# A change to a kernel

A Trainium2 kernel in raw Bass. Each change is traced through the code before it is run; then its result is given, and at the end why.

## The inputs

From the reference program:

~~~python
kernel_name = 'mk_seq_postln_d2_jaxref_r4_781a82'
~~~

The reference program's inputs, by name, type and shape:

~~~text
L0_attn_x: float32 [8, 512, 256]
L0_attn_in_proj_w: float32 [1024, 256]
L0_attn_conv_w: float32 [512, 1, 4]
L0_attn_conv_b: float32 [512]
L0_attn_x_proj_w: float32 [257, 512]
L0_attn_dt_proj_w: float32 [512, 1]
L0_attn_dt_proj_b: float32 [512]
L0_attn_A_log: float32 [1, 128]
L0_attn_norm_w: float32 [512]
L0_attn_out_proj_w: float32 [256, 512]
L0_ffn_w1_w: float32 [1024, 256]
L0_ffn_w1_s: float32 [1024]
L0_ffn_w2_w: float32 [1024, 256]
L0_ffn_w2_s: float32 [1024]
L0_ffn_h1_w: float32 [1024, 1024]
L0_ffn_h1_s: float32 [1024]
L0_ffn_h2_w: float32 [1024, 1024]
L0_ffn_h2_s: float32 [1024]
L0_ffn_w3_w: float32 [256, 1024]
L0_ffn_w3_s: float32 [256]
L1_attn_w_qkv: float32 [768, 256]
L1_attn_w_swiglu: float32 [512, 256]
L1_attn_w_out: float32 [256, 256]
L1_ffn_gate_w: float32 [256, 8]
L1_ffn_fc_w: float32 [8, 256, 1024]
L1_ffn_proj_w: float32 [8, 1024, 256]
~~~

## The kernel

This version passes the check below. Parts that the changes do not touch are left out, as marked.

~~~python
from contextlib import ExitStack
import concourse.bass as bass
from concourse import mybir
import numpy as np
F32 = mybir.dt.float32
BF16 = mybir.dt.bfloat16
U32 = mybir.dt.uint32
ALU = mybir.AluOpType
ACT = mybir.ActivationFunctionType
P = 128
BATCH, SEQ, DIM = 8, 512, 256
INNER = 512
STATE = 128
TAPS = 4
HID = 1024
EXPERTS = 8
TT = SEQ // P
KD = DIM // P
KI = INNER // P
KH = HID // P
PARTS = 3
BLK = 32
BANK = 512
LN_EPS = 1e-5
RMS_EPS = 1.1920929e-07
FIRST = 1
def hold(eng, passed):
    eng.sem_inc(passed, 1)
def project_phase(nc, bank, d):
    with ExitStack() as ctx:
        def sb(name, shape, dt=F32):
            return ctx.enter_context(nc.sbuf_tensor(name, shape, dt))
        counts = []
        def sem(name):
            counts.append(ctx.enter_context(nc.semaphore(name)))
            return counts[-1]
        def dma_sem(name):
            return ctx.enter_context(nc.semaphore(name))
# ... lines 39 to 88 left out
        def _(sp):
            for q in counts:
                sp.sem_inc(q, FIRST)
            for dst, src in ((wx, "wxT"), (wbc, "wbcT"), (cw, "conv_w"), (cb, "conv_b"),
                             (dtw, "dt_w"), (dtb, "dt_b"), (ident, "ident")):
                sp.dma_start(dst[:], d[src]).then_inc(w_in, 16)
            with sp.Fori(0, BATCH // 2) as pair:
                for h in range(2):
                    s = pair * 2 + h
                    for c in range(2):
                        sp.wait_ge(bc_cp, FIRST + s * 2 + c + 1)
                        sp.dma_start(d["BC"][s * 2 + c], bc[:, c]).then_inc(bc_out, 16)
                    for i in range(TT):
                        n = s * TT + i
                        sp.wait_ge(hi_ok, FIRST + n * 2 + 2)
                        sp.wait_ge(mid_ok, FIRST + n * 2 + 2)
                        sp.wait_ge(lo_ok, FIRST + n * 2 + 2)
                        for v in range(2):
                            for c in range(PARTS):
                                sp.dma_start(d["STEP"][v, c, n],
                                             part[:, i % 2, v, c]).then_inc(part_out, 16)
                        if i == 0:
                            sp.wait_ge(bc_out, 16 * 2 * (s + 1))
                            sp.sem_inc(bc_free, 1)
                        sp.wait_ge(part_out, 16 * 2 * PARTS * (n + 1))
                        sp.sem_inc(part_free, 1)
        @block.gpsimd
        def _(pool):
            with pool.Fori(0, BATCH // 2) as pair:
                for h in range(2):
                    s = pair * 2 + h
                    pool.wait_ge(xi_ps, FIRST + s * KI)
                    pool.dma_start(xT[:, h], d["xT"][s]).then_inc(x_in, 16)
        @block.tensor
        def _(pe):
            pe.wait_ge(w_in, 16 * 7)
            with pe.Fori(0, BATCH // 2) as pair:
                for h in range(2):
                    s = pair * 2 + h
                    pe.wait_ge(x_in, 16 * (s + 1))
                    pe.wait_ge(val_ok, FIRST + s * 2 * TT)
                    for e in range(KI):
                        for k in range(KD):
                            mm = pe.matmul(bank[:, e], wx[:, k, e * P:(e + 1) * P], xT[:, h, k],
                                           start=(k == 0), stop=(k == KD - 1))
                        mm.then_inc(xi_ps, 1)
                    pe.wait_ge(xc_ok, FIRST + (s + 1) * KI)
                    pe.wait_ge(bc_cp, FIRST + s * 2)
                    for c in range(2):
                        for k in range(KI):
                            mm = pe.matmul(bank[:, 4 + c], wbc[:, k, 1 + c * STATE:1 + (c + 1) * STATE],
                                           xc[:, k], start=(k == 0), stop=(k == KI - 1))
                        mm.then_inc(bc_ps, 1)
                    pe.wait_ge(r_cp, FIRST + s)
                    for i in range(TT):
                        for k in range(KI):
                            mm = pe.matmul(bank[:, 6, i:i + 1], xc[:, k, i * P:(i + 1) * P], wbc[:, k, 0:1],
                                           start=(k == 0), stop=(k == KI - 1))
                    mm.then_inc(r_ps, 1)
                    pe.wait_ge(xi_cp, FIRST + (s + 1) * KI)
                    for i in range(TT):
                        for k in range(KI):
                            mm = pe.transpose(bank[:, i, k * P:(k + 1) * P], xc[:, k, i * P:(i + 1) * P],
                                              ident[:])
                        mm.then_inc(u_ps, 1)
        @block.scalar
        def _(act):
            with act.Fori(0, BATCH // 2) as pair:
                for h in range(2):
                    s = pair * 2 + h
                    act.wait_ge(pad0, FIRST + 1)
                    act.wait_ge(tap, FIRST + s * KI * TAPS)
                    for e in range(KI):
                        act.wait_ge(xi_ps, FIRST + s * KI + e + 1)
                        act.activation(xpad[:, e, TAPS - 1:], bank[:, e], ACT.Copy).then_inc(xi_cp, 1)
                    act.wait_ge(u_ps, FIRST + s * TT)
                    for e in range(KI):
                        act.wait_ge(tap, FIRST + (s * KI + e + 1) * TAPS)
                        act.activation(xc[:, e], conv[:, e], ACT.Silu).then_inc(xc_ok, 1)
                    act.wait_ge(bc_free, FIRST + s)
                    for c in range(2):
                        act.wait_ge(bc_ps, FIRST + s * 2 + c + 1)
                        act.activation(bc[:, c], bank[:, 4 + c], ACT.Copy).then_inc(bc_cp, 1)
                    for i in range(TT):
                        n, j = s * TT + i, i % 2
                        act.wait_ge(pre_ok, FIRST + n + 1)
                        act.activation(mag[:, j], pre[:, j], ACT.Abs).then_inc(abs_ok, 1)
                        act.wait_ge(abs_ok, FIRST + n + 1)
                        act.activation(mag[:, j], mag[:, j], ACT.Exp, scale=-1.0).then_inc(exp_ok, 1)
                        act.wait_ge(one_ok, FIRST + n + 1)
                        act.activation(lnw[:, j], one[:, j], ACT.Ln).then_inc(ln_ok, 1)
                        act.wait_ge(part_free, FIRST + n)
                        for v in range(2):
                            act.wait_ge(val_ok, FIRST + n * 2 + v + 1)
                            act.activation(part[:, j, v, 0], val[:, j, v], ACT.Copy).then_inc(hi_ok, 1)
                        for v in range(2):
                            act.wait_ge(rest_ok, FIRST + n * 2 + v + 1)
                            act.activation(part[:, j, v, 1], rest[:, j, v], ACT.Copy).then_inc(mid_ok, 1)
        @block.vector
        def _(dve):
            dve.memset(xpad[:, :, 0:TAPS - 1], 0.0).then_inc(pad0, 1)
            dve.wait_ge(w_in, 16 * 7)
            dve.wait_ge(pad0, FIRST + 1)
            with dve.Fori(0, BATCH // 2) as pair:
                for h in range(2):
                    s = pair * 2 + h
                    dve.wait_ge(xc_ok, FIRST + s * KI)
                    for e in range(KI):
                        dve.wait_ge(xi_cp, FIRST + s * KI + e + 1)
                        for t in range(TAPS):
                            at = (s * KI + e) * TAPS + t
                            if t == 0:
                                dve.tensor_scalar(conv[:, e], xpad[:, e, 0:SEQ], cw[:, e, 0:1], cb[:, e:e + 1],
                                                  ALU.mult, ALU.add).then_inc(tap, 1)
                            else:
                                dve.wait_ge(tap, FIRST + at)
                                dve.scalar_tensor_tensor(out=conv[:, e], in0=xpad[:, e, t:t + SEQ],
                                                         scalar=cw[:, e, t:t + 1], in1=conv[:, e],
                                                         op0=ALU.mult, op1=ALU.add).then_inc(tap, 1)
                    dve.wait_ge(r_ps, FIRST + s + 1)
                    dve.tensor_copy(r[:, :], bank[:, 6, 0:TT]).then_inc(r_cp, 1)
                    dve.wait_ge(r_cp, FIRST + s + 1)
                    for i in range(TT):
                        n, j = s * TT + i, i % 2
                        dve.scalar_tensor_tensor(out=pre[:, j], in0=dtw[:], scalar=r[:, i:i + 1], in1=dtb[:],
                                                 op0=ALU.mult, op1=ALU.add).then_inc(pre_ok, 1)
                        dve.wait_ge(exp_ok, FIRST + n + 1)
                        dve.tensor_scalar(one[:, j], mag[:, j], 1.0, None, ALU.add).then_inc(one_ok, 1)
                        dve.wait_ge(one_ok, FIRST + n + 1)
                        dve.wait_ge(ln_ok, FIRST + n + 1)
                        dve.scalar_tensor_tensor(out=mag[:, j], in0=one[:, j], scalar=-1.0, in1=mag[:, j],
                                                 op0=ALU.add, op1=ALU.subtract).then_inc(err_ok, 1)
                        dve.wait_ge(err_ok, FIRST + n + 1)
                        dve.tensor_tensor(lnw[:, j], lnw[:, j], mag[:, j], ALU.subtract).then_inc(log_ok, 1)
                        dve.wait_ge(log_ok, FIRST + n + 1)
                        dve.wait_ge(hi_ok, FIRST + n * 2)
                        dve.scalar_tensor_tensor(out=val[:, j, 0], in0=pre[:, j], scalar=0.0, in1=lnw[:, j],
                                                 op0=ALU.max, op1=ALU.add).then_inc(val_ok, 1)
                        dve.wait_ge(val_ok, FIRST + n * 2 + 1)
                        dve.wait_ge(u_ps, FIRST + n + 1)
                        dve.tensor_tensor(val[:, j, 1], val[:, j, 0], bank[:, i], ALU.mult).then_inc(val_ok, 1)
                        for v in range(2):
                            dve.wait_ge(hi_ok, FIRST + n * 2 + v + 1)
                            dve.wait_ge(val_ok, FIRST + n * 2 + v + 1)
                            dve.tensor_tensor(rest[:, j, v], val[:, j, v], part[:, j, v, 0],
                                              ALU.subtract).then_inc(rest_ok, 1)
                        for v in range(2):
                            dve.wait_ge(mid_ok, FIRST + n * 2 + v + 1)
                            dve.wait_ge(rest_ok, FIRST + n * 2 + v + 1)
                            dve.tensor_tensor(part[:, j, v, 2], rest[:, j, v], part[:, j, v, 1],
                                              ALU.subtract).then_inc(lo_ok, 1)
PAIRS = BATCH // 2
GROUP = 4
ROUND = 2 * BLK
UNITS = 2 * BLK
POOL_COLS = 320
DT_BANKS, V_BANKS = 2, 4
A_SLOTS = 4
H_SLOTS = 2 * 2 * GROUP
CREDIT = 2 * UNITS
def scan_phase(nc, bank, d):
    with ExitStack() as ctx:
        def sb(name, shape, dt=F32):
            return ctx.enter_context(nc.sbuf_tensor(name, shape, dt))
        def sem(name):
            return ctx.enter_context(nc.semaphore(name))
        pick = sb("s_pick", [P, BLK, P], BF16)
        a_log = sb("s_a_log", [P, 1])
        a_neg = sb("s_a_neg", [P, 2])
        step = sb("s_step", [P, 2, 2, 2, INNER], BF16)
        bcol = sb("s_bcol", [P, 2, 2, BLK])
        ccol = sb("s_ccol", [P, 2, 2, BLK])
        cdiag = sb("s_cdiag", [P, 2, 2, GROUP, BLK // GROUP, 32])
        decay = sb("s_decay", [P, A_SLOTS, INNER])
        kept = sb("s_kept", [P, 2, INNER])
        h = sb("s_h", [P, H_SLOTS, INNER])
        y = sb("s_y", [P, 2, INNER])
        w_in = sem("s_w_in")
        zeroed = sem("s_zeroed")
        a_ok = sem("s_a_ok")
        in_blk = [sem("s_in_blk0"), sem("s_in_blk1")]
        diag_ok = sem("s_diag_ok")
        dt_ps = sem("s_dt_ps")
        v_ps = sem("s_v_ps")
        decay_ok = sem("s_decay_ok")
        pool_kept = sem("s_pool_kept")
        dve_kept = sem("s_dve_kept")
        h_ok = sem("s_h_ok")
        h_zero = sem("s_h_zero")
        read_ok = sem("s_read_ok")
        y_cp = sem("s_y_cp")
        y_out = sem("s_y_out")
        passed = sem("s_passed")
        sp_passed = sem("s_sp_passed")
        block = ctx.enter_context(nc.Block())
        DT0, V0, Y0 = 0, DT_BANKS, DT_BANKS + V_BANKS
        def units(pair, it):
            return pair * (SEQ * 2) + it * (ROUND * 2)
        def groups(pair, it):
            return pair * (SEQ * 2 // GROUP) + it * (ROUND * 2 // GROUP)
        def blocks(pair, it):
            return pair * (SEQ // BLK * 2) + it * 4
        @block.sync
        def _(sp):
            sp.dma_start(pick[:], d["pick"]).then_inc(w_in, 16)
            sp.dma_start(a_log[:], d["A_log"]).then_inc(w_in, 16)
            sp.wait_ge(zeroed, 2)
            with sp.Fori(0, PAIRS) as pair:
                with sp.Fori(0, SEQ // ROUND) as it:
                    u0 = units(pair, it)
                    for k in range(2):
                        sp.wait_ge(h_ok, u0 + CREDIT + (k + 1) * UNITS - 2 * UNITS)
                        hold(sp, sp_passed)
                        sp.wait_ge(diag_ok, blocks(pair, it) + CREDIT + 2 * k + 2 - 4)
                        hold(sp, sp_passed)
                        for b in range(2):
                            s = pair * 2 + b
                            t0 = it * 2 + k
                            for v in range(2):
                                for c in range(PARTS):
                                    sp.dma_start(step[c * BLK:(c + 1) * BLK, k, b, v],
                                                 d["STEP_BLK"][v, c, s * (SEQ // BLK) + t0]).then_inc(in_blk[k], 16)
                            for c, dst in ((0, bcol), (1, ccol)):
                                sp.dma_start(dst[:, k, b],
                                             d["BC"][s * 2 + c, :, bass.ds(it * ROUND + k * BLK, BLK)]
                                             ).then_inc(in_blk[k], 16)
        IN_ONE = 2 * (2 * PARTS + 2) * 16
        @block.tensor
        def _(pe):
            pe.sem_inc(read_ok, CREDIT)
            pe.wait_ge(w_in, 32)
            with pe.Fori(0, PAIRS) as pair:
                with pe.Fori(0, SEQ // ROUND) as it:
                    u0, g0 = units(pair, it), groups(pair, it)
                    blk0 = pair * (SEQ // ROUND) + it
                    def read_out(k, g, b):
                        last = k * UNITS + (g * GROUP + GROUP - 1) * 2 + b
                        pe.wait_ge(h_ok, u0 + CREDIT + last + 1)
                        if g == 0:
                            pe.wait_ge(y_cp, blocks(pair, it) + CREDIT + 2 * k + b + 1 - 2)
                        for q in range(GROUP):
                            slot = (2 * (g * GROUP + q) + b) % H_SLOTS
                            mm = pe.matmul(bank[q * 32:(q + 1) * 32, Y0 + b], cdiag[:, k, b, q, g],
                                           h[:, slot], start=(g == 0), stop=(g == BLK // GROUP - 1))
                        mm.then_inc(read_ok, 1)
                    for k in range(2):
                        pe.wait_ge(in_blk[k], (blk0 + 1) * IN_ONE)
                        pe.wait_ge(diag_ok, blocks(pair, it) + CREDIT + 2 * k + 2)
                        for t in range(BLK):
                            for b in range(2):
                                u = k * UNITS + 2 * t + b
                                pe.wait_ge(decay_ok, u0 + CREDIT + u + 1 - DT_BANKS)
                                pe.matmul(bank[:, DT0 + u % DT_BANKS], pick[:, t], step[:, k, b, 0],
                                          start=True, stop=True).then_inc(dt_ps, 1)
                                pe.wait_ge(h_ok, u0 + CREDIT + u + 1 - V_BANKS)
                                pe.matmul(bank[:, V0 + u % V_BANKS], pick[:, t], step[:, k, b, 1],
                                          start=True, stop=True).then_inc(v_ps, 1)
                            g = t // GROUP
                            if t % GROUP == 1 and (k or g):
                                read_out(k if g else 0, g - 1 if g else BLK // GROUP - 1, 0)
                            if t % GROUP == 2 and (k or g):
                                read_out(k if g else 0, g - 1 if g else BLK // GROUP - 1, 1)
                    read_out(1, BLK // GROUP - 1, 0)
                    read_out(1, BLK // GROUP - 1, 1)
        @block.scalar
        def _(act):
            act.sem_inc(decay_ok, CREDIT)
            act.sem_inc(y_cp, CREDIT)
            act.dma_start(a_neg[:, 0:1], d["A_log"]).then_inc(y_out, 16)
            act.wait_ge(y_out, 16)
            act.wait_ge(w_in, 32)
            act.activation(a_neg[:, 0:1], a_log[:], ACT.Exp).then_inc(a_ok, 1)
            act.wait_ge(a_ok, 1)
            act.activation(a_neg[:, 1:2], a_neg[:, 0:1], ACT.Copy, scale=-1.0).then_inc(a_ok, 1)
            act.wait_ge(a_ok, 2)
            with act.Fori(0, PAIRS) as pair:
                with act.Fori(0, SEQ // ROUND) as it:
                    u0, g0 = units(pair, it), groups(pair, it)
                    y0 = blocks(pair, it)
                    def y_copy(k, b):
                        act.wait_ge(read_ok, g0 + CREDIT + (k + 1) * (UNITS // GROUP) - (1 - b))
                        act.wait_ge(y_out, 16 + 16 * GROUP * (y0 + 2 * k + b))
                        act.activation(y[:, b], bank[:, Y0 + b], ACT.Copy).then_inc(y_cp, 1)
                        act.wait_ge(y_cp, y0 + CREDIT + 2 * k + b + 1)
                        s = pair * 2 + b
                        for q in range(GROUP):
                            act.dma_start(d["Y_BLK"][s * (SEQ // BLK) + it * 2 + k, q],
                                          y[q * 32:q * 32 + BLK // GROUP, b]).then_inc(y_out, 16)
                    for u in range(2 * UNITS):
                        act.wait_ge(dt_ps, u0 + u + 1)
                        act.wait_ge(pool_kept, u0 + CREDIT + u + 1 - A_SLOTS)
                        act.wait_ge(dve_kept, u0 + CREDIT + u + 1 - A_SLOTS)
                        act.activation(decay[:, u % A_SLOTS], bank[:, DT0 + u % DT_BANKS], ACT.Exp,
                                       scale=a_neg[:, 1:2]).then_inc(decay_ok, 1)
                        if u == UNITS + 10:
                            y_copy(0, 0)
                        if u == UNITS + 12:
                            y_copy(0, 1)
                    y_copy(1, 0)
                    y_copy(1, 1)
            act.wait_ge(y_out, 16 + 16 * GROUP * BATCH * (SEQ // BLK))
        def kept_waits(eng, pair, u0, u):
            eng.wait_ge(decay_ok, u0 + CREDIT + u + 1)
            eng.wait_ge(h_ok, u0 + CREDIT + u + 1 - 2)
            if u < 2:
                eng.wait_ge(h_zero, (pair + 1) * 2)
        @block.gpsimd
        def _(pool):
            pool.memset(step[:], 0.0).then_inc(zeroed, 1)
            pool.memset(cdiag[:], 0.0).then_inc(zeroed, 1)
            pool.sem_inc(pool_kept, CREDIT)
            pool.sem_inc(diag_ok, CREDIT)
            with pool.Fori(0, PAIRS) as pair:
                with pool.Fori(0, SEQ // ROUND) as it:
                    u0, g0 = units(pair, it), groups(pair, it)
                    blk0 = pair * (SEQ // ROUND) + it
                    def diagonals(k):
                        pool.wait_ge(in_blk[k], (blk0 + 1) * IN_ONE)
                        pool.wait_ge(zeroed, 2)
                        pool.wait_ge(read_ok, g0 + CREDIT + (k + 1) * (UNITS // GROUP) - 2 * (UNITS // GROUP))
                        for b in range(2):
                            flat = cdiag[:, k, b].rearrange("p q c m -> p q (c m)")
                            hold(pool, passed)
                            pool.tensor_copy(flat[:, :, 0:33 * 7 + 1:33],
                                             ccol[:, k, b].rearrange("p (c q) -> p q c", q=GROUP)
                                             ).then_inc(diag_ok, 1)
                    diagonals(0)
                    for u in range(2 * UNITS):
                        if u == UNITS // 2:
                            diagonals(1)
                        kept_waits(pool, pair, u0, u)
                        pool.tensor_tensor(kept[:, u % 2, 0:POOL_COLS], decay[:, u % A_SLOTS, 0:POOL_COLS],
                                           h[:, (u - 2) % H_SLOTS, 0:POOL_COLS], ALU.mult).then_inc(pool_kept, 1)
        @block.vector
        def _(dve):
            dve.sem_inc(dve_kept, CREDIT)
            dve.sem_inc(h_ok, CREDIT)
            with dve.Fori(0, PAIRS) as pair:
                dve.wait_ge(read_ok, pair * (SEQ * 2 // GROUP) + CREDIT)
                for b in range(2):
                    dve.memset(h[:, H_SLOTS - 2 + b], 0.0).then_inc(h_zero, 1)
                with dve.Fori(0, SEQ // ROUND) as it:
                    u0, g0 = units(pair, it), groups(pair, it)
                    blk0 = pair * (SEQ // ROUND) + it
                    for u in range(2 * UNITS):
                        k, t, b = u // UNITS, u % UNITS // 2, u % 2
                        kept_waits(dve, pair, u0, u)
                        dve.tensor_tensor(kept[:, b, POOL_COLS:], decay[:, u % A_SLOTS, POOL_COLS:],
                                          h[:, (u - 2) % H_SLOTS, POOL_COLS:], ALU.mult).then_inc(dve_kept, 1)
                        dve.wait_ge(pool_kept, u0 + CREDIT + u + 1)
                        dve.wait_ge(dve_kept, u0 + CREDIT + u + 1)
                        dve.wait_ge(v_ps, u0 + u + 1)
                        if u % (2 * GROUP) == b:
                            dve.wait_ge(read_ok, g0 + CREDIT + u // (2 * GROUP) * 2 + b + 1 - 4)
                        if u % UNITS == 0:
                            dve.wait_ge(in_blk[k], (blk0 + 1) * IN_ONE)
                        dve.scalar_tensor_tensor(out=h[:, u % H_SLOTS], in0=bank[:, V0 + u % V_BANKS],
                                                 scalar=bcol[:, k, b, t:t + 1], in1=kept[:, b],
                                                 op0=ALU.mult, op1=ALU.add).then_inc(h_ok, 1)
def mix_phase(nc, bank, d, out):
    with ExitStack() as ctx:
        def sb(name, shape, dt=F32):
            return ctx.enter_context(nc.sbuf_tensor(name, shape, dt))
        def sem(name):
            return ctx.enter_context(nc.semaphore(name))
# ... lines 454 to 480 left out
        def S(name):
            if name not in sems:
                sems[name] = sem("m_" + name)
            return sems[name]
        DMA_SEMS = "w_in y_in x_in xT_in fc_in pj_in out_dma".split()
# ... lines 486 to 493 left out
        NW = len(names)
        @block.sync
        def _(sp):
            for name, q in sems.items():
                if name not in DMA_SEMS:
                    sp.sem_inc(q, FIRST)
            for k in names:
                sp.dma_start(w[k][:], d[k]).then_inc(S("w_in"), 16)
            with sp.Fori(0, BATCH) as s:
                sp.wait_ge(S("fc_ok"), FIRST + s * EXPERTS * KH)
                hold(sp, S("sp_passed"))
                sp.wait_ge(S("pj_ps"), FIRST + s * EXPERTS * TT)
                hold(sp, S("sp_passed"))
                sp.dma_start(yt, d["Y_TILES"][s]).then_inc(S("y_in"), 16)
                sp.wait_ge(S("out_ok"), FIRST + s)
                hold(sp, S("sp_passed"))
                sp.dma_start(x[:], d["x_tiles"][s]).then_inc(S("x_in"), 16)
                for e in range(EXPERTS):
                    sp.wait_ge(S("fc_ps"), FIRST + (s * EXPERTS + e) * KH + 2 * KH - 2 * KH)
                    hold(sp, S("sp_passed"))
                    sp.dma_start(fc[:, e % 2], d["fc"][e]).then_inc(S("fc_in"), 16)
                    sp.wait_ge(S("pj_ps"), FIRST + (s * EXPERTS + e) * TT)
                    hold(sp, S("sp_passed"))
                    sp.dma_start(pj[:, e % 2], d["pj"][e]).then_inc(S("pj_in"), 16)
                sp.wait_ge(S("lnx"), FIRST + (s + 1) * 4 * TT)
                hold(sp, S("sp_passed"))
                sp.dma_start(out[s], xn[:]).then_inc(S("out_dma"), 16)
                sp.wait_ge(S("out_dma"), 16 * (s + 1))
                sp.sem_inc(S("out_ok"), 1)
        @block.gpsimd
        def _(pool):
            pool.memset(eps_ln, LN_EPS).then_inc(S("const_ok"), 1)
            pool.memset(eps_rms, RMS_EPS).then_inc(S("const_ok"), 1)
            with pool.Fori(0, BATCH) as s:
                pool.wait_ge(S("z_ps"), FIRST + s * TT)
                pool.dma_start(xT[:], d["xT"][s]).then_inc(S("xT_in"), 16)
        @block.tensor
        def _(pe):
            pe.wait_ge(S("w_in"), 16 * NW)
            def product(dst, lhs, rhs, n):
                for k in range(n):
                    mm = pe.matmul(dst, lhs(k), rhs(k), start=(k == 0), stop=(k == n - 1))
                return mm
            def turn(s, which, src_sem, src_n, first_bank, free):
                for i in range(TT):
                    pe.wait_ge(src_sem, FIRST + src_n + i + 1)
                    if i == 0:
                        for f, n in free:
                            pe.wait_ge(f, FIRST + n)
                    for k in range(KD):
                        mm = pe.transpose(bank[:, first_bank + k, i * P:(i + 1) * P],
                                          xn[:, i, k * P:(k + 1) * P], w["ident"][:])
                mm.then_inc(S(which), 1)
            with pe.Fori(0, BATCH) as s:
                pe.wait_ge(S("xT_in"), 16 * (s + 1))
# ... lines 549 to 552 left out
                for i in range(TT):
                    pe.wait_ge(S("g_ok"), FIRST + s * TT + i + 1)
                    for k in range(KI):
                        mm = pe.transpose(bank[:, 4 + i, k * P:(k + 1) * P], yt[:, i, k * P:(k + 1) * P],
                                          w["ident"][:])
                    mm.then_inc(S("gT_ps"), 1)
                for i in range(TT):
                    pe.wait_ge(S("gT_ok"), FIRST + s * TT + i + 1)
# ... lines 561 to 605 left out
                for c in range(2 * KD):
                    for i in range(TT):
                        mm = pe.transpose(bank[:, c, i * P:(i + 1) * P], ha[:, i, c * P:(c + 1) * P], w["ident"][:])
                    mm.then_inc(S("qkT_ps"), 1)
                pe.wait_ge(S("yc_ok"), FIRST + (s + 1) * KD)
                for f in range(2 * KD):
# ... lines 612 to 620 left out
                for i in range(TT):
                    mm = product(bank[:, 4, i * EXPERTS:(i + 1) * EXPERTS], lambda k: cT[:, k, i * P:(i + 1) * P],
                                 lambda k: w["gate"][:, k], KD)
                mm.then_inc(S("lg_ps"), 1)
                def up(e):
                    pe.wait_ge(S("fc_in"), 16 * (s * EXPERTS + e + 1))
                    for j in range(KH):
                        n = (s * EXPERTS + e) * KH + j
                        if e or j >= 4:
                            pe.wait_ge(S("fc_ok"), FIRST + n - 3)
                        product(bank[:, j % 4], lambda k: fc[:, e % 2, k, j * P:(j + 1) * P], lambda k: cT[:, k], KD
                                ).then_inc(S("fc_ps"), 1)
                def down(e):
                    hid = (ha, hb)[e % 2]
                    pe.wait_ge(S("pj_in"), 16 * (s * EXPERTS + e + 1))
                    pe.wait_ge(S("fc_ok"), FIRST + (s * EXPERTS + e + 1) * KH)
                    for i in range(TT):
                        if e:
                            pe.wait_ge(S("acc"), FIRST + (s * (EXPERTS - 1) + e - 1) * TT + i + 1)
                        elif i == 0:
                            pe.wait_ge(S("gw_ok"), FIRST + (s + 1) * TT)
                        product(bank[:, 4 + i, 0:DIM], lambda k: hid[:, k, i * P:(i + 1) * P],
                                lambda k: pj[:, e % 2, k], KH).then_inc(S("pj_ps"), 1)
# ... lines 644 to 649 left out
        def _(act):
            act.wait_ge(S("w_in"), 16 * NW)
            act.wait_ge(S("const_ok"), FIRST + 2)
            def inverse_root(dst, src, scale, eps, ln_sem, ok_sem, n):
                act.activation(dst, src, ACT.Ln, bias=eps, scale=scale).then_inc(ln_sem, 1)
                act.wait_ge(ln_sem, FIRST + n + 1)
                act.activation(dst, dst, ACT.Exp, scale=-0.5).then_inc(ok_sem, 1)
            def norm(s, m):
                act.wait_ge(S("mv_ok"), FIRST + (s * 4 + m + 1) * TT)
                inverse_root(sm[:, 0:TT], mv[:, :, 1], 1.0, eps_ln, S("ln_l"), S("ln_ok"), s * 4 + m)
            with act.Fori(0, BATCH) as s:
# ... lines 661 to 676 left out
                act.wait_ge(S("xt_ps"), FIRST + 2 * s + 1)
                act.activation(cT[:, 0], bank[:, 4], ACT.Copy).then_inc(S("xt_a"), 1)
                for j in range(KH):
                    act.wait_ge(S("gate_ps"), FIRST + s * KH + j + 1)
# ... lines 681 to 699 left out
                act.wait_ge(S("xnT_ps"), FIRST + s + 1)
                act.activation(cT[:, 0], bank[:, 0], ACT.Copy).then_inc(S("xnT_a"), 1)
                for i in range(TT):
                    act.wait_ge(S("qk_ps"), FIRST + s * TT + i + 1)
# ... lines 704 to 717 left out
                act.wait_ge(S("xt_ps"), FIRST + 2 * s + 2)
                act.activation(cT[:, 0], bank[:, 0], ACT.Copy).then_inc(S("xt_a"), 1)
                act.wait_ge(S("nmx_ok"), FIRST + s + 1)
                for i in range(TT):
# ... lines 722 to 734 left out
        def _(dve):
            dve.wait_ge(S("w_in"), 16 * NW)
            def norm(s, m, src):
# ... lines 738 to 747 left out
                for i in range(TT):
                    dve.tensor_scalar(xn[:, i], src[:, i], mv[:, i, 0:1], sm[:, i:i + 1],
                                      ALU.subtract, ALU.mult).then_inc(S("lnx"), 1)
            with dve.Fori(0, BATCH) as s:
                for i in range(TT):
                    dve.wait_ge(S("rs_ok"), FIRST + s + 1)
                    dve.wait_ge(S("z_ok"), FIRST + s * TT + i + 1)
                    dve.scalar_tensor_tensor(out=yt[:, i], in0=yt[:, i], scalar=sm[:, 12 + i:13 + i], in1=sz[:, i],
                                             op0=ALU.mult, op1=ALU.mult).then_inc(S("g1"), 1)
                for i in range(TT):
                    dve.wait_ge(S("g1"), FIRST + s * TT + i + 1)
                    dve.tensor_tensor(yt[:, i], yt[:, i], w["norm_w"][:], ALU.mult).then_inc(S("g_ok"), 1)
                dve.wait_ge(S("x_in"), 16 * (s + 1))
                for i in range(TT):
# ... lines 762 to 767 left out
                for j in range(KH):
                    dve.wait_ge(S("silu_ok"), FIRST + s * KH + j + 1)
                    dve.wait_ge(S("up_ps"), FIRST + s * KH + j + 1)
                    dve.scalar_tensor_tensor(out=ha[:, j], in0=bank[:, 2 + j % 2], scalar=w["s2"][:, j:j + 1],
                                             in1=hb[:, j], op0=ALU.mult, op1=ALU.mult).then_inc(S("hid_ok"), 1)
                for i in range(TT):
                    dve.wait_ge(S("w3_ps"), FIRST + s * TT + i + 1)
                    dve.tensor_tensor(x[:, i], bank[:, 4 + i, 0:DIM], w["s3"][:], ALU.mult).then_inc(S("w3_s"), 1)
                for i in range(TT):
                    dve.wait_ge(S("w3_s"), FIRST + s * TT + i + 1)
# ... lines 778 to 794 left out
                for c in range(KD):
# ... lines 796 to 798 left out
                    kv, cw, ckv, one = hb[:, 4 + c], ha[:, 4 + c], ha[:, 6 + c], hb[:, 6 + c]
                    dve.tensor_tensor(kv, hb[:, c], bank[:, 4 + c], ALU.mult).then_inc(S("kv_ok"), 1)
                    dve.memset(one, 1.0).then_inc(S("one_ok"), 1)
                    dve.wait_ge(S("one_ok"), FIRST + n)
                    dve.tensor_tensor_scan(cw, one, hb[:, c], 0.0, ALU.mult, ALU.add).then_inc(S("cw_ok"), 1)
                    dve.wait_ge(S("kv_ok"), FIRST + n)
                    dve.tensor_tensor_scan(ckv, one, kv, 0.0, ALU.mult, ALU.add).then_inc(S("ckv_ok"), 1)
                    dve.wait_ge(S("cw_ok"), FIRST + n)
                    dve.tensor_scalar(cw, cw, 1e-6, None, ALU.add).then_inc(S("d1_ok"), 1)
                    dve.wait_ge(S("d1_ok"), FIRST + n)
                    dve.wait_ge(S("eq_ok"), FIRST + n)
                    dve.scalar_tensor_tensor(out=cw, in0=hb[:, 2 + c], scalar=1.0, in1=cw, op0=ALU.add,
                                             op1=ALU.mult).then_inc(S("den_ok"), 1)
                    dve.wait_ge(S("den_ok"), FIRST + n)
                    dve.reciprocal(cw, cw).then_inc(S("rec_ok"), 1)
                    dve.wait_ge(S("rec_ok"), FIRST + n)
                    dve.wait_ge(S("ckv_ok"), FIRST + n)
                    dve.tensor_tensor(one, ckv, cw, ALU.mult).then_inc(S("yc_ok"), 1)
                for c in range(KD):
                    dve.wait_ge(S("sg_ok"), FIRST + s * KD + c + 1)
# ... lines 819 to 869 left out
def block_kernel(nc, d, out):
    with ExitStack() as ctx:
        bank = ctx.enter_context(nc.psum_tensor("bank", [P, 8, BANK], F32))
        step = nc.dram_tensor("step_parts", (2 * PARTS * BATCH * SEQ, INNER), BF16, kind="Internal").ap()
        bcm = nc.dram_tensor("b_and_c", (BATCH * 2 * STATE, SEQ), F32, kind="Internal").ap()
        y = nc.dram_tensor("y_scan", (BATCH * SEQ, INNER), F32, kind="Internal").ap()
# ... lines 876 to 884 left out
def kernel(**inputs):
# ... lines 886 to 888 left out
    def tall(a):
        return a.reshape(a.shape[0] // P, P, -1).transpose(1, 0, 2)
    def row(a):
        return np.broadcast_to(a.reshape(1, -1), (P, a.size))
    def col(a):
        return a.reshape(-1, P).T
# ... lines 895 to 922 left out
    for k, a in arrays.items():
        a = np.ascontiguousarray(a)
        feed[f"in_{k}"] = a
        d[k] = nc.dram_tensor(f"in_{k}", a.shape, mybir.dt.from_np(a.dtype), kind="ExternalInput").ap()
    out = nc.dram_tensor("out", (BATCH, P, TT, DIM), F32, kind="ExternalOutput").ap()
# ... lines 928 to 931 left out
~~~

## The check

Each version is built for the chip and then run in the instruction-level simulator with its race detector on. The run must end, and the outputs must be finite and agree with the reference within bounds. A version can fail by a data race, a semaphore race, a deadlock, NaN or inf, wrong values, a read of memory that it has not written, or a refusal by the build. The simulator fills memory that was never written with NaN and refuses most reads of bytes that still belong to an earlier tile.

## Change 1, to the kernel above

~~~diff
--- before.py
+++ after.py
@@ -237,15 +237,19 @@
                             dve.wait_ge(rest_ok, FIRST + n * 2 + v + 1)
                             dve.tensor_tensor(part[:, j, v, 2], rest[:, j, v], part[:, j, v, 1],
                                               ALU.subtract).then_inc(lo_ok, 1)
-PAIRS = BATCH // 2
+LANES = 4
+TEAMS = BATCH // LANES
 GROUP = 4
-ROUND = 2 * BLK
-UNITS = 2 * BLK
-POOL_COLS = 320
-DT_BANKS, V_BANKS = 2, 4
-A_SLOTS = 4
-H_SLOTS = 2 * 2 * GROUP
-CREDIT = 2 * UNITS
+CHUNKS = BLK // GROUP
+UNITS = LANES * BLK
+READS = LANES * CHUNKS
+HALVES = 2
+TURNS = SEQ // (HALVES * BLK)
+POOL_COLS = 352
+DT_BANKS, V_BANKS, Y_BANKS = 2, 4, LANES // 2
+A_SLOTS = 6
+H_SLOTS = 2 * LANES * GROUP
+CREDIT = HALVES * UNITS
 def scan_phase(nc, bank, d):
     with ExitStack() as ctx:
         def sb(name, shape, dt=F32):
@@ -255,18 +259,18 @@
         pick = sb("s_pick", [P, BLK, P], BF16)
         a_log = sb("s_a_log", [P, 1])
         a_neg = sb("s_a_neg", [P, 2])
-        step = sb("s_step", [P, 2, 2, 2, INNER], BF16)
-        bcol = sb("s_bcol", [P, 2, 2, BLK])
-        ccol = sb("s_ccol", [P, 2, 2, BLK])
-        cdiag = sb("s_cdiag", [P, 2, 2, GROUP, BLK // GROUP, 32])
+        step = sb("s_step", [P, HALVES, LANES, 2, INNER], BF16)
+        bcol = sb("s_bcol", [P, HALVES, LANES, BLK])
+        ccol = sb("s_ccol", [P, HALVES, LANES, BLK])
+        cdiag = sb("s_cdiag", [P, HALVES, LANES, GROUP, CHUNKS, 32])
         decay = sb("s_decay", [P, A_SLOTS, INNER])
-        kept = sb("s_kept", [P, 2, INNER])
+        kept = sb("s_kept", [P, LANES, INNER])
         h = sb("s_h", [P, H_SLOTS, INNER])
-        y = sb("s_y", [P, 2, INNER])
+        y = sb("s_y", [P, Y_BANKS, INNER])
         w_in = sem("s_w_in")
         zeroed = sem("s_zeroed")
         a_ok = sem("s_a_ok")
-        in_blk = [sem("s_in_blk0"), sem("s_in_blk1")]
+        in_blk = [sem(f"s_in_blk{k}") for k in range(HALVES)]
         diag_ok = sem("s_diag_ok")
         dt_ps = sem("s_dt_ps")
         v_ps = sem("s_v_ps")
@@ -282,74 +286,69 @@
         sp_passed = sem("s_sp_passed")
         block = ctx.enter_context(nc.Block())
         DT0, V0, Y0 = 0, DT_BANKS, DT_BANKS + V_BANKS
-        def units(pair, it):
-            return pair * (SEQ * 2) + it * (ROUND * 2)
-        def groups(pair, it):
-            return pair * (SEQ * 2 // GROUP) + it * (ROUND * 2 // GROUP)
-        def blocks(pair, it):
-            return pair * (SEQ // BLK * 2) + it * 4
+        IN_ONE = LANES * (2 * PARTS + 2) * 16
+        def turns(team, it):
+            return team * TURNS + it
         @block.sync
         def _(sp):
             sp.dma_start(pick[:], d["pick"]).then_inc(w_in, 16)
             sp.dma_start(a_log[:], d["A_log"]).then_inc(w_in, 16)
             sp.wait_ge(zeroed, 2)
-            with sp.Fori(0, PAIRS) as pair:
-                with sp.Fori(0, SEQ // ROUND) as it:
-                    u0 = units(pair, it)
-                    for k in range(2):
-                        sp.wait_ge(h_ok, u0 + CREDIT + (k + 1) * UNITS - 2 * UNITS)
+            with sp.Fori(0, TEAMS) as team:
+                with sp.Fori(0, TURNS) as it:
+                    n = turns(team, it)
+                    for k in range(HALVES):
+                        sp.wait_ge(h_ok, n * (HALVES * UNITS) + CREDIT + (k + 1 - HALVES) * UNITS)
                         hold(sp, sp_passed)
-                        sp.wait_ge(diag_ok, blocks(pair, it) + CREDIT + 2 * k + 2 - 4)
+                        sp.wait_ge(diag_ok, n * (HALVES * LANES) + CREDIT + (k + 1 - HALVES) * LANES)
                         hold(sp, sp_passed)
-                        for b in range(2):
-                            s = pair * 2 + b
-                            t0 = it * 2 + k
+                        for b in range(LANES):
+                            s = team * LANES + b
                             for v in range(2):
                                 for c in range(PARTS):
                                     sp.dma_start(step[c * BLK:(c + 1) * BLK, k, b, v],
-                                                 d["STEP_BLK"][v, c, s * (SEQ // BLK) + t0]).then_inc(in_blk[k], 16)
+                                                 d["STEP_BLK"][v, c, s * (SEQ // BLK) + it * HALVES + k]
+                                                 ).then_inc(in_blk[k], 16)
                             for c, dst in ((0, bcol), (1, ccol)):
                                 sp.dma_start(dst[:, k, b],
-                                             d["BC"][s * 2 + c, :, bass.ds(it * ROUND + k * BLK, BLK)]
+                                             d["BC"][s * 2 + c, :, bass.ds((it * HALVES + k) * BLK, BLK)]
                                              ).then_inc(in_blk[k], 16)
-        IN_ONE = 2 * (2 * PARTS + 2) * 16
         @block.tensor
         def _(pe):
             pe.sem_inc(read_ok, CREDIT)
             pe.wait_ge(w_in, 32)
-            with pe.Fori(0, PAIRS) as pair:
-                with pe.Fori(0, SEQ // ROUND) as it:
-                    u0, g0 = units(pair, it), groups(pair, it)
-                    blk0 = pair * (SEQ // ROUND) + it
-                    def read_out(k, g, b):
-                        last = k * UNITS + (g * GROUP + GROUP - 1) * 2 + b
-                        pe.wait_ge(h_ok, u0 + CREDIT + last + 1)
-                        if g == 0:
-                            pe.wait_ge(y_cp, blocks(pair, it) + CREDIT + 2 * k + b + 1 - 2)
+            with pe.Fori(0, TEAMS) as team:
+                with pe.Fori(0, TURNS) as it:
+                    n = turns(team, it)
+                    u0 = n * (HALVES * UNITS)
+                    def read_out(g, b):
+                        k, c = g // CHUNKS, g % CHUNKS
+                        pe.wait_ge(h_ok, u0 + CREDIT + (g + 1) * GROUP * LANES - LANES + b + 1)
+                        if c == 0 and b % 2 == 0:
+                            pe.wait_ge(y_cp, (n * HALVES + k) * Y_BANKS + CREDIT + b // 2 + 1 - Y_BANKS)
                         for q in range(GROUP):
-                            slot = (2 * (g * GROUP + q) + b) % H_SLOTS
-                            mm = pe.matmul(bank[q * 32:(q + 1) * 32, Y0 + b], cdiag[:, k, b, q, g],
-                                           h[:, slot], start=(g == 0), stop=(g == BLK // GROUP - 1))
+                            slot = ((g * GROUP + q) * LANES + b) % H_SLOTS
+                            mm = pe.matmul(bank[q * 32:(q + 1) * 32, Y0 + b // 2], cdiag[:, k, b, q, c],
+                                           h[:, slot], start=(c == 0 and b % 2 == 0),
+                                           stop=(c == CHUNKS - 1 and b % 2 == 1))
                         mm.then_inc(read_ok, 1)
-                    for k in range(2):
-                        pe.wait_ge(in_blk[k], (blk0 + 1) * IN_ONE)
-                        pe.wait_ge(diag_ok, blocks(pair, it) + CREDIT + 2 * k + 2)
+                    for k in range(HALVES):
+                        pe.wait_ge(in_blk[k], (n + 1) * IN_ONE)
+                        pe.wait_ge(diag_ok, (n * HALVES + k + 1) * LANES + CREDIT)
                         for t in range(BLK):
-                            for b in range(2):
-                                u = k * UNITS + 2 * t + b
+                            for b in range(LANES):
+                                u = k * UNITS + LANES * t + b
                                 pe.wait_ge(decay_ok, u0 + CREDIT + u + 1 - DT_BANKS)
                                 pe.matmul(bank[:, DT0 + u % DT_BANKS], pick[:, t], step[:, k, b, 0],
                                           start=True, stop=True).then_inc(dt_ps, 1)
                                 pe.wait_ge(h_ok, u0 + CREDIT + u + 1 - V_BANKS)
                                 pe.matmul(bank[:, V0 + u % V_BANKS], pick[:, t], step[:, k, b, 1],
                                           start=True, stop=True).then_inc(v_ps, 1)
-                            g = t // GROUP
-                            if t % GROUP == 1 and (k or g):
-                                read_out(k if g else 0, g - 1 if g else BLK // GROUP - 1, 0)
-                            if t % GROUP == 2 and (k or g):
-                                read_out(k if g else 0, g - 1 if g else BLK // GROUP - 1, 1)
-                    read_out(1, BLK // GROUP - 1, 0)
-                    read_out(1, BLK // GROUP - 1, 1)
+                            g = k * CHUNKS + t // GROUP
+                            if g:
+                                read_out(g - 1, t % GROUP)
+                    for b in range(LANES):
+                        read_out(HALVES * CHUNKS - 1, b)
         @block.scalar
         def _(act):
             act.sem_inc(decay_ok, CREDIT)
@@ -361,87 +360,95 @@
             act.wait_ge(a_ok, 1)
             act.activation(a_neg[:, 1:2], a_neg[:, 0:1], ACT.Copy, scale=-1.0).then_inc(a_ok, 1)
             act.wait_ge(a_ok, 2)
-            with act.Fori(0, PAIRS) as pair:
-                with act.Fori(0, SEQ // ROUND) as it:
-                    u0, g0 = units(pair, it), groups(pair, it)
-                    y0 = blocks(pair, it)
-                    def y_copy(k, b):
-                        act.wait_ge(read_ok, g0 + CREDIT + (k + 1) * (UNITS // GROUP) - (1 - b))
-                        act.wait_ge(y_out, 16 + 16 * GROUP * (y0 + 2 * k + b))
-                        act.activation(y[:, b], bank[:, Y0 + b], ACT.Copy).then_inc(y_cp, 1)
-                        act.wait_ge(y_cp, y0 + CREDIT + 2 * k + b + 1)
-                        s = pair * 2 + b
-                        for q in range(GROUP):
-                            act.dma_start(d["Y_BLK"][s * (SEQ // BLK) + it * 2 + k, q],
-                                          y[q * 32:q * 32 + BLK // GROUP, b]).then_inc(y_out, 16)
-                    for u in range(2 * UNITS):
+            with act.Fori(0, TEAMS) as team:
+                with act.Fori(0, TURNS) as it:
+                    n = turns(team, it)
+                    u0 = n * (HALVES * UNITS)
+                    def y_copy(k, j):
+                        act.wait_ge(read_ok, (n * HALVES + k + 1) * READS + CREDIT - (LANES - 2 * j - 2))
+                        at = (n * HALVES + k) * Y_BANKS + j
+                        act.wait_ge(y_out, 16 + 16 * GROUP * 2 * at)
+                        act.activation(y[:, j], bank[:, Y0 + j], ACT.Copy).then_inc(y_cp, 1)
+                        act.wait_ge(y_cp, at + CREDIT + 1)
+                        for b in range(2 * j, 2 * j + 2):
+                            s = team * LANES + b
+                            for q in range(GROUP):
+                                row = q * 32 + b % 2 * CHUNKS
+                                act.dma_start(d["Y_BLK"][s * (SEQ // BLK) + it * HALVES + k, q],
+                                              y[row:row + CHUNKS, j]).then_inc(y_out, 16)
+                    for u in range(HALVES * UNITS):
                         act.wait_ge(dt_ps, u0 + u + 1)
                         act.wait_ge(pool_kept, u0 + CREDIT + u + 1 - A_SLOTS)
                         act.wait_ge(dve_kept, u0 + CREDIT + u + 1 - A_SLOTS)
                         act.activation(decay[:, u % A_SLOTS], bank[:, DT0 + u % DT_BANKS], ACT.Exp,
                                        scale=a_neg[:, 1:2]).then_inc(decay_ok, 1)
-                        if u == UNITS + 10:
-                            y_copy(0, 0)
-                        if u == UNITS + 12:
-                            y_copy(0, 1)
-                    y_copy(1, 0)
-                    y_copy(1, 1)
+                        k, late = u // UNITS, u % UNITS
+                        if k and late in (24, 28):
+                            y_copy(k - 1, (late - 24) // 4)
+                    for j in range(Y_BANKS):
+                        y_copy(HALVES - 1, j)
             act.wait_ge(y_out, 16 + 16 * GROUP * BATCH * (SEQ // BLK))
-        def kept_waits(eng, pair, u0, u):
+        def kept_waits(eng, team, u0, u):
             eng.wait_ge(decay_ok, u0 + CREDIT + u + 1)
-            eng.wait_ge(h_ok, u0 + CREDIT + u + 1 - 2)
-            if u < 2:
-                eng.wait_ge(h_zero, (pair + 1) * 2)
+            eng.wait_ge(h_ok, u0 + CREDIT + u + 1 - LANES)
+            if u < LANES:
+                eng.wait_ge(h_zero, (team + 1) * LANES)
         @block.gpsimd
         def _(pool):
             pool.memset(step[:], 0.0).then_inc(zeroed, 1)
             pool.memset(cdiag[:], 0.0).then_inc(zeroed, 1)
             pool.sem_inc(pool_kept, CREDIT)
             pool.sem_inc(diag_ok, CREDIT)
-            with pool.Fori(0, PAIRS) as pair:
-                with pool.Fori(0, SEQ // ROUND) as it:
-                    u0, g0 = units(pair, it), groups(pair, it)
-                    blk0 = pair * (SEQ // ROUND) + it
+            with pool.Fori(0, TEAMS) as team:
+                with pool.Fori(0, TURNS) as it:
+                    n = turns(team, it)
+                    u0 = n * (HALVES * UNITS)
                     def diagonals(k):
-                        pool.wait_ge(in_blk[k], (blk0 + 1) * IN_ONE)
+                        pool.wait_ge(in_blk[k], (n + 1) * IN_ONE)
                         pool.wait_ge(zeroed, 2)
-                        pool.wait_ge(read_ok, g0 + CREDIT + (k + 1) * (UNITS // GROUP) - 2 * (UNITS // GROUP))
-                        for b in range(2):
+                        pool.wait_ge(read_ok, (n * HALVES + k + 1 - HALVES) * READS + CREDIT)
+                        for b in range(LANES):
                             flat = cdiag[:, k, b].rearrange("p q c m -> p q (c m)")
+                            first = b % 2 * CHUNKS
                             hold(pool, passed)
-                            pool.tensor_copy(flat[:, :, 0:33 * 7 + 1:33],
+                            pool.tensor_copy(flat[:, :, first:first + 33 * (CHUNKS - 1) + 1:33],
                                              ccol[:, k, b].rearrange("p (c q) -> p q c", q=GROUP)
                                              ).then_inc(diag_ok, 1)
                     diagonals(0)
-                    for u in range(2 * UNITS):
+                    for u in range(HALVES * UNITS):
                         if u == UNITS // 2:
                             diagonals(1)
-                        kept_waits(pool, pair, u0, u)
-                        pool.tensor_tensor(kept[:, u % 2, 0:POOL_COLS], decay[:, u % A_SLOTS, 0:POOL_COLS],
-                                           h[:, (u - 2) % H_SLOTS, 0:POOL_COLS], ALU.mult).then_inc(pool_kept, 1)
+                        kept_waits(pool, team, u0, u)
+                        pool.tensor_tensor(kept[:, u % LANES, 0:POOL_COLS], decay[:, u % A_SLOTS, 0:POOL_COLS],
+                                           h[:, (u - LANES) % H_SLOTS, 0:POOL_COLS], ALU.mult).then_inc(pool_kept, 1)
         @block.vector
         def _(dve):
             dve.sem_inc(dve_kept, CREDIT)
             dve.sem_inc(h_ok, CREDIT)
-            with dve.Fori(0, PAIRS) as pair:
-                dve.wait_ge(read_ok, pair * (SEQ * 2 // GROUP) + CREDIT)
-                for b in range(2):
-                    dve.memset(h[:, H_SLOTS - 2 + b], 0.0).then_inc(h_zero, 1)
-                with dve.Fori(0, SEQ // ROUND) as it:
-                    u0, g0 = units(pair, it), groups(pair, it)
-                    blk0 = pair * (SEQ // ROUND) + it
-                    for u in range(2 * UNITS):
-                        k, t, b = u // UNITS, u % UNITS // 2, u % 2
-                        kept_waits(dve, pair, u0, u)
-                        dve.tensor_tensor(kept[:, b, POOL_COLS:], decay[:, u % A_SLOTS, POOL_COLS:],
-                                          h[:, (u - 2) % H_SLOTS, POOL_COLS:], ALU.mult).then_inc(dve_kept, 1)
+            with dve.Fori(0, TEAMS) as team:
+                dve.wait_ge(read_ok, team * (TURNS * HALVES * READS) + CREDIT)
+                for b in range(LANES):
+                    dve.memset(h[:, H_SLOTS - LANES + b], 0.0).then_inc(h_zero, 1)
+                with dve.Fori(0, TURNS) as it:
+                    n = turns(team, it)
+                    u0 = n * (HALVES * UNITS)
+                    def keep(u):
+                        kept_waits(dve, team, u0, u)
+                        dve.tensor_tensor(kept[:, u % LANES, POOL_COLS:], decay[:, u % A_SLOTS, POOL_COLS:],
+                                          h[:, (u - LANES) % H_SLOTS, POOL_COLS:], ALU.mult).then_inc(dve_kept, 1)
+                    keep(0)
+                    for u in range(HALVES * UNITS):
+                        k, t, b = u // UNITS, u % UNITS // LANES, u % LANES
+                        if u + 1 < HALVES * UNITS:
+                            keep(u + 1)
                         dve.wait_ge(pool_kept, u0 + CREDIT + u + 1)
                         dve.wait_ge(dve_kept, u0 + CREDIT + u + 1)
                         dve.wait_ge(v_ps, u0 + u + 1)
-                        if u % (2 * GROUP) == b:
-                            dve.wait_ge(read_ok, g0 + CREDIT + u // (2 * GROUP) * 2 + b + 1 - 4)
+                        if u % (GROUP * LANES) == b:
+                            dve.wait_ge(read_ok, n * (HALVES * READS) + CREDIT
+                                        + (u // (GROUP * LANES) - 2) * LANES + b + 1)
                         if u % UNITS == 0:
-                            dve.wait_ge(in_blk[k], (blk0 + 1) * IN_ONE)
+                            dve.wait_ge(in_blk[k], (n + 1) * IN_ONE)
                         dve.scalar_tensor_tensor(out=h[:, u % H_SLOTS], in0=bank[:, V0 + u % V_BANKS],
                                                  scalar=bcol[:, k, b, t:t + 1], in1=kept[:, b],
                                                  op0=ALU.mult, op1=ALU.add).then_inc(h_ok, 1)
~~~

### Trace

1. Hunks in order.
- Constants: PAIRS gives way to LANES=4, TEAMS=2; CHUNKS=8, UNITS=128, READS=32, HALVES=2, TURNS=8, POOL_COLS=352, Y_BANKS=2, A_SLOTS=6, H_SLOTS=32, CREDIT=256.
- Buffers: `step`, `bcol`, `ccol`, `cdiag`, `kept` are resized; `decay` has 6 slots, `h` 32; `in_blk` stays at two semaphores.
- sync: loads for four lanes, new thresholds on `h_ok` and `diag_ok`, IN_ONE=512.
- tensor: `read_out(g, b)` puts two lanes in one Y bank, moves `start`/`stop`, and is called at every t once g is nonzero.
- scalar: `y_copy(k, j)` copies one bank for two lanes, called at late 24 and 28.
- gpsimd: the diagonals shift by 8 for odd lanes; `kept` has slot u % 4.
- vector: `keep(u + 1)` is issued ahead of the h update; four memsets of `h`.

2. Space, in bytes per partition: pick 8192, step 16384, bcol 1024, ccol 1024, cdiag 32768, decay 12288, kept 8192, h 65536, y 4096, a_log and a_neg 12. The sum is 149516, far below the roughly 208 KiB usable. PSUM banks are 0-1 for dt, 2-5 for v, 6-7 for y: all eight, none twice.

3. Do the diagonals land inside a block? For an odd lane, `first` = 8 and the slice is 8:240:33, eight elements in a row of 256. Element c sits at 33c+8 = 32c + (c+8), so column c+8 of chunk c. An even lane uses column c. `row = q * 32 + b % 2 * CHUNKS` reads the same rows. GpSimd touches only SBUF here, and `zeroed` orders the memset first. The layout is consistent.

4. Does sharing a Y bank lose a partial sum? The first write per quadrant is c=0, b even, with start true; b odd follows with start false. By the Trainium skill's PSUM page, a write without the first flag accumulates where the bit is set, and the even lane has just set it over those columns and quadrant. The other lane's columns of `cdiag` are zero, so it adds zero if h is finite. Every later c and both lanes keep start false, so nothing clears the bits until the next half. The sums survive.

5. Does the early `keep` overwrite a `kept` slot still in use? `keep(u+1)` writes slot (u+1)%4, last read by h update u-3. Its wait is `h_ok` >= u0+256+(u+1)+1-4 = u0+256+u-2, which holds once update u-3 has completed. It also covers the producer of h slot (u+1-4)%32. `decay_ok` covers `decay`. For the first trip u=0, `h_zero` >= 4 covers slots 28 to 31, which `(u - LANES) % H_SLOTS` names for u = 0 to 3. GpSimd uses the same waits on columns 0:352; DVE takes 352:512. No gap between the halves.

6. Are h slots free before reuse? At u=32, DVE waits `read_ok` >= 256 + (2-2)*4 + 0 + 1 = 257, so read_out(0,0) must be done; slot 0 belongs to group 0. PE issues read_out(0,0) at t=4, after units 16 to 19, so it is reached before unit 32 is needed. GpSimd's reads are covered by `pool_kept`. The `decay` reuse at u waits for both kept counters at u-6 complete. PE's dt bank u%2 waits for `decay_ok` through u-2, and v bank u%4 for `h_ok` through u-4.

7. Initial loads, n=0. For k=0, sync waits `h_ok` >= 256-128 and `diag_ok` >= 256-4; for k=1, 256 and 256. All are met by the credits. Each half makes 4*(6+2)=32 DMAs, 512 counts, equal to IN_ONE. GpSimd's diagonals(1) comes at u=64 and needs `in_blk[1]` >= 512 and `read_ok` >= 256. PE's k=1 entry needs `diag_ok` >= 264: 256 plus eight copies. These pass.

8. Can PE and ACT still meet around the handoff of a Y bank between halves? Take n=0.
- First half: read_out(0,0) at t=4 has c=0, b=0 and waits `y_cp` >= 0+256+0+1-2 = 255. The credit of 256 passes it. For b=2 the threshold is 256, also met.
- Second half, k=1, t=0 to 3: g = 8, so read_out(7, t) is issued. c=7, no `y_cp` wait. At t=3 the final lane of half 0 is read, and units through 128+15 have been issued.
- k=1, t=4: the b loop issues u = 128+16 to 128+19. Then g = 8+1 = 9 and `read_out(g - 1, t % GROUP)` is read_out(8, 0): k=1, c=0, b=0. Its line `pe.wait_ge(y_cp, (n * HALVES + k) * Y_BANKS + CREDIT + b // 2 + 1 - Y_BANKS)` gives 2+256+0+1-2 = 257.

9. Who takes `y_cp` to 257? Its increments are the credit of 256 and the `.then_inc(y_cp, 1)` in `y_copy`. The first such call is under `if k and late in (24, 28)`, hence at u = 128+24 = 152, after the activation of unit 152. ACT reaches that only through `act.wait_ge(dt_ps, u0 + u + 1)` for each unit up to 152, that is `dt_ps` >= 153.

10. Who takes `dt_ps` to 153? PE alone, one per dt matmul. When it stands at read_out(8,0) it has issued units 0 to 147, so `dt_ps` ends at 148. ACT finishes unit 147 and then waits at unit 148 for `dt_ps` >= 149. Unit 148 is issued at t=5, behind PE's `y_cp` wait. PE waits for ACT and ACT waits for PE.

11. Is a slip by one possible in that count? Unit 152 is t = 24/4 = 6 of the half, while the bank is wanted after t=4. The gap is five units, not one. In the previous code the bank was wanted after t=5 with two lanes, so units through 64+11 had been issued and the copy came after 64+10: satisfied. The other bank was wanted after 64+13 and copied after 64+12. With four lanes the second pair has the same fault: read_out(8,2) after t=6 has units through 128+27, while `y_copy(0, 1)` follows 128+28.

12. Could another path release it? The other `y_copy` calls stand after ACT's unit loop, which cannot end. DVE's h updates stop after unit 147 for lack of `v_ps`, GpSimd for lack of `decay_ok`; neither adds to `y_cp` or `dt_ps`. No timing of DMAs changes these counts.

13. Anything before it? Through unit 147, the Y banks are written only by PE, dt banks are handed over by `dt_ps`/`decay_ok`, v banks by `v_ps`/`h_ok`. The left-out lines of project_phase and block_kernel are not changed by the diff. Row bounds q*32+8+8 stay within 128. No data race or build refusal follows from the printed lines.

14. Weighing: steps 8 to 10 give a cycle that every schedule meets in the first turn of the first team: PE at `y_cp` >= 257, ACT at `dt_ps` >= 149. The layout, accumulation and slot checks closed. The forecast is a deadlock in the scan phase, before any output is written.

Verdict before the run: it deadlocks (chance of passing: 2 in 100).

### Result

The version deadlocked.

~~~text
DeadlockException: Deadlock detected!
simulate(): machine quiescent with 21 timeline(s) still parked — deadlock:
  Core 0: ACT waits for PE, PE waits for ACT.
  The program has branches, so an instruction said to be still to come may never run.
  Core 0: ACT is stuck at I-5029 (RegisterAlu, just before kernel.py:383): s_dt_ps (Sem134) is 148 and must be >= 149. PE I-1925 (Matmult, kernel.py:342) adds 1 on each pass of its loop, and PE is stuck in that loop at I-2996; 255 more instructions would add to it.
  Core 0: PE is stuck at I-2996 (Matmult, kernel.py:331): s_y_cp (Sem142) is 256 and must be >= 257. ACT I-5081 (Activation, kernel.py:371) would add 1, but comes 21 instructions after I-5029, where ACT is stuck; 3 more instructions would add to it.
  Core 0: DVE is stuck at I-9297 (EventSemaphore, just before kernel.py:437): s_decay_ok (Sem136) is 404 and must be >= 405. ACT I-3848 (Activation, kernel.py:383) adds 1 on each pass of its loop, and ACT is stuck in that loop at I-5029; 255 more instructions would add to it.
  Core 0: PL is stuck at I-6961 (EventSemaphore, just before kernel.py:422): s_decay_ok (Sem136) is 404 and mu
~~~

## Trying a fix

Steps 8 to 11 found this: PE's `s_y_cp` stays 256 against 257, ACT's `s_dt_ps` 148 against 149. Each copy must follow a unit PE has issued: late 5 to 19 for bank 0, 13 to 27 for bank 1. Units 16 and 20 fit both.

~~~diff
--- before.py
+++ after.py
@@ -384,6 +384,6 @@
                                        scale=a_neg[:, 1:2]).then_inc(decay_ok, 1)
                         k, late = u // UNITS, u % UNITS
-                        if k and late in (24, 28):
-                            y_copy(k - 1, (late - 24) // 4)
+                        if k and late in (16, 20):
+                            y_copy(k - 1, (late - 16) // 4)
                     for j in range(Y_BANKS):
                         y_copy(HALVES - 1, j)
~~~

Copy 0 needs `read_out(7, 1)`, issued after late 7; copy 1 needs `read_out(7, 3)`, issued after late 15, so neither waits on a later decay. The new risk is what the deadlock hid: 6 decay slots do not divide 256 units, so unit 0 of a turn reuses unit 252's slot. The closing `y_copy` waits for `read_out(15, 3)`, hence for every use. Space is unchanged, so passing is likely. Chance of passing: 90 in 100.

The patched version passed the check.

The run confirms that both copies now fall between the last read into the old bank and the next claim on it, and that the turn boundary holds, in the simulator; the patched version was not run on a chip. The patch cures the fault: it only moves two copies earlier in ACT's order, adds no wait and gives up no part of the change. No other place needs mending for it.

## Why change 1 failed

The deciding rule comes from the code: each engine's program blocks on a count that only the other's later instruction can raise. No timing changes those counts, so a chip would hang too (not run). Before the change, each copy stood one unit before the last unit issued ahead of PE's `y_cp` wait, so the same order of waits closed.

The trace in hindsight. The forecast was right, by the real cause; steps 8 to 10 decided it.

Step 12 is false where it says "DVE's h updates stop after unit 147 for lack of `v_ps`". `keep(u + 1)` precedes each update, so at u=147 DVE stops in `keep(148)` on `decay_ok` >= 405, as the message shows. The last update is unit 146, and `v_ps` for unit 147 does not hold it.

Step 6 covers `decay` reuse within a turn only. Across turns the slot of unit 0 was last used by unit 252, not 250, and the closing `y_copy` waits are what order that.

Step 11's second fault, the copy after 128+28 against units through 128+27, follows from the code but was never reached; the patched version, with 20, lacks it. Its pass settles, in the simulator, the doubts on bank sharing and `kept` reuse.

To carry over. When a change alters how many units one time step issues, or after which step a bank is wanted again, recount each hard-coded position at which another engine drains a bank: it must come late enough that the last read into the old contents can be issued without a later unit of the draining engine, and no later than the last unit issued before the bank is wanted again.
